# A change to a kernel

A Trainium2 kernel in raw Bass. Each change is traced through the code before it is run; then its result is given, and at the end why.

## The inputs

From the reference program:

~~~python
kernel_name = 'mk_vit_tower_d1_tok_img768_r4_4915f4'
~~~

The reference program's inputs, by name, type and shape:

~~~text
x: float32 [4, 3, 64, 64]
L0_tok_W0: float32 [64, 48]
L0_tok_b0: float32 [64]
L0_tok_W1: float32 [64, 192]
L0_tok_b1: float32 [64]
L0_tok_W2: float32 [64, 768]
L0_tok_b2: float32 [64]
L0_tok_Wf: float32 [192, 192]
L0_tok_bf: float32 [192]
L0_tok_idx0: int32 [4096]
L0_tok_idx1: int32 [1024]
L0_tok_idx2: int32 [256]
L0_attn_W_qkv: float32 [2304, 192]
L0_attn_W_out: float32 [192, 768]
L0_ffn_Wr: float32 [192, 8]
L0_ffn_w1: float32 [8, 192, 768]
L0_ffn_w3: float32 [8, 192, 768]
L0_ffn_w2: float32 [8, 768, 192]
L0_ffn_s1: float32 [192, 768]
L0_ffn_s3: float32 [192, 768]
L0_ffn_s2: float32 [768, 192]
~~~

## The kernel

This version passes the check below. Parts that the changes do not touch are left out, as marked.

~~~python
from contextlib import ExitStack
import numpy as np
import concourse.bass as bass
from concourse import mybir
ALU = mybir.AluOpType
ACT = mybir.ActivationFunctionType
AX = mybir.AxisListType
F32 = mybir.dt.float32
F32R = mybir.dt.float32r
I32 = mybir.dt.int32
P = 128
B = 4
# ... lines 13 to 18 left out
TOK = 256
N = B * TOK
NT = N // P
D = 192
KC = 2
TAIL = D - P
DW = P + 2 * TAIL
PLANES = 3
HEADS = 12
DH = 64
INNER = HEADS * DH
PAIRS = HEADS // 2
AHEAD = PAIRS // 2
LOGIT_GAIN = 8.0
EXPERTS = 8
FF = 768
FM = FF // P
CAP = 320
CT = (P, P, CAP - 2 * P)
SLOTS = EXPERTS * CAP
# ... lines 39 to 42 left out
RW = DW + 2
INIT_ROWS = 5
TRASH = N
LN_EPS = 1e-5
W13 = 2 * FF
def vit_tower(nc, ins, out):
    with ExitStack() as ctx:
        def sem(name):
            return ctx.enter_context(nc.semaphore(name))
        def sb(name, shape, dt=F32, where=ctx):
            return where.enter_context(nc.sbuf_tensor(name, shape, dt))
        slots_in = nc.dram_tensor("slots_in", [SLOTS, RW], F32, kind="Internal").ap()
        bank = ctx.enter_context(nc.psum_tensor("bank", [P, 8, 512], F32))
        ident = sb("ident", [P, P])
        tri = sb("tri", [P, P])
        iota8 = sb("iota8", [P, NT, EXPERTS])
        h = sb("h", [P, NT, D])
        x2_lo = sb("x2_lo", [P, KC, N], F32R)
        raw = sb("raw", [P, 2, KC * W13])
        ws = sb("ws", [P, PLANES, W13], F32R)
        we = sb("we", [P, 2, PLANES, W13], F32R)
        w2s = sb("w2s", [P, FM, D])
        w2e = sb("w2e", [P, 2, FM, D])
        empty = sb("empty", [P, INIT_ROWS, RW])
        token_no = sb("token_no", [P, NT], I32)
        trash_no = sb("trash_no", [P, INIT_ROWS], I32)
        wr_raw = sb("wr_raw", [P, KC, EXPERTS])
        wr = sb("wr", [P, PLANES, EXPERTS], F32R)
# ... lines 71 to 78 left out
        early = ExitStack()
        wq = sb("wq", [P, PLANES, 3 * INNER], F32R, early)
        wo = sb("wo", [P, PAIRS, D], F32, early)
        negmax = sb("negmax", [P, 3, 2], F32, early)
        rowsum = sb("rowsum", [P, 3, 2], F32, early)
        rinv = sb("rinv", [P, 3, 2], F32, early)
        tok = ExitStack()
        idx0 = sb("idx0_s", [P, 2 * GP], I32, tok)
        idx12 = sb("idx12_s", [P, N1 + N2], I32, tok)
        patch_no = sb("patch_no", [P, 8 + 2], F32, tok)
        x12 = sb("x12", [P, X12], F32, tok)
        x12_hi = sb("x12_hi", [P, X12], F32R, tok)
        x12_lo = sb("x12_lo", [P, X12], F32R, tok)
        x2p = sb("x2p", [2 * C2, 2, N2], F32, tok)
        x1p = sb("x1p", [B * C1, N1], F32, tok)
        g0 = sb("g0", [P, 2, GP, B * CH], F32, tok)
        s0 = sb("s0", [P, 2, B, GP * CH], F32, tok)
        s1g = sb("s1g", [P, B, 96], F32, tok)
        s2g = sb("s2g", [P, B, 96], F32, tok)
        w0t = sb("w0t", [GP * CH, EMB], F32, tok)
        w1t = sb("w1t", [96, 2, EMB], F32, tok)
        w2t = sb("w2t", [96, 8, EMB], F32, tok)
        i1m = sb("i1m", [P, 2, 2 * P], F32, tok)
        i2m = sb("i2m", [B * 16, 2, B * P], F32, tok)
        bcat = sb("bcat", [P, 2], F32, tok)
        wft = sb("wft", [P, 2, D], F32, tok)
        x0t = sb("x0t", [GP * CH, 2, B, P], F32, tok)
        x1t = sb("x1t", [96, 2, B, 64], F32, tok)
        x2t = sb("x2t", [96, 8, B, 16], F32, tok)
        o1s = sb("o1s", [P, 2, EMB], F32, tok)
        o2s = sb("o2s", [EMB, EMB], F32, tok)
        cat_a = sb("cat_a", [P, 2, B, P], F32, tok)
        cat_b = sb("cat_b", [EMB + 1, 2, B, P], F32, tok)
        tok.close()
# ... lines 113 to 121 stand in the diff
        ot = sb("ot", [P, PAIRS, TOK], F32, early)
        early.close()
        late = ctx.enter_context(ExitStack())
        xs = sb("xs", [P, 2, NT, RW], F32, late)
        x2_hi = sb("x2_hi", [P, KC, N], F32R, late)
        hs = sb("hs", [P, FM, N], F32, late)
        gate = sb("gate", [P, 2, 512], F32, late)
        rk = sb("rk", [P, 2, NT, 4], F32, late)
        slot = sb("slot", [P, 2, NT], I32, late)
# ... lines 131 to 133 left out
        big = [sb(f"rt{i}", [P, NT, EXPERTS], F32, late) for i in range(5)]
# ... lines 135 to 140 left out
        he = sb("he", [P, FM, CAP], F32, late)
        xd = sb("xd", [P, 2, 3, RW], F32, late)
        wn = sb("wn", [P, 2, 3, 2], F32, late)
        xd_hi = sb("xd_hi", [P, KC, CAP], F32R, late)
        xd_lo = sb("xd_lo", [P, KC, CAP], F32R, late)
        ye = sb("ye", [P, 2, 3, D], F32, late)
        consts_in = sem("consts_in")
        idx_in = sem("idx_in")
        wqkv_in = sem("wqkv_in")
        wo_in = sem("wo_in")
        wr_in = sem("wr_in")
        w2s_in = sem("w2s_in")
        idx12_in, x12_in = sem("idx12_in"), sem("x12_in")
# ... lines 154 to 160 stand in the diff
        slots_empty = sem("slots_empty")
        scattered = sem("scattered")
        out_base = sem("out_base")
        trash_zeroed = sem("trash_zeroed")
        added = [sem("added_0"), sem("added_1")]
        x12_split = sem("x12_split")
        picks = sem("picks")
        picked = sem("picked")
# ... lines 169 to 183 left out
        q_hi_ready = sem("q_hi_ready")
        k_hi_ready = sem("k_hi_ready")
        q_ready = sem("q_ready")
        k_ready = sem("k_ready")
        q_moved = [sem(f"q_moved_{i}") for i in range(AHEAD)]
        k_moved = [sem(f"k_moved_{i}") for i in range(AHEAD)]
# ... lines 190 to 194 left out
        norm_done = sem("norm_done")
# ... lines 196 to 203 left out
        reg_waited = sem("reg_waited")
        raw_split = sem("raw_split")
# ... lines 206 to 232 left out
        onehot = we[:].rearrange("p a c n -> p (a c n)")
        STEPS = ["t2", "o2", "i2_0", "i2_1", "t1", "o1", "t0_0", "a_0", "t0_1a", "a_1a", "t0_1b", "a_1b"]
        STEP = {s: i + 1 for i, s in enumerate(STEPS)}
# ... lines 236 to 242 left out
        def _(sp):
            sp.dma_start(idx0[:], ins["idx0"]).then_inc(idx_in, 16)
            sp.dma_start(idx12[:], ins["idx12"].broadcast_to((P, N1 + N2))).then_inc(idx12_in, 16)
            sp.dma_start(patch_no[:], ins["patch_no"]).then_inc(idx12_in, 16)
            sp.dma_start(x12[:], ins["x12"]).then_inc(x12_in, 16)
            raw_qkv = raw[:].rearrange("p a c -> p (a c)")[:, 0:KC * 3 * INNER]
            for dst, src in ((ident, "ident"), (w2t, "w2t"), (w1t, "w1t"), (w0t, "w0t"), (i1m, "i1m"), (i2m, "i2m"),
                             (bcat, "bcat"), (wft, "wft"), (tri, "tri"), (iota8, "iota8"), (token_no, "token_no"),
                             (trash_no, "trash_no")):
                sp.dma_start(dst[:], ins[src]).then_inc(consts_in, 16)
# ... lines 253 to 277 stand in the diff
                sp.dma_start(xd[:, par, 0:2, :], full).then_inc(xd_in[par], 16)
                sp.dma_start(xd[0:CT[2], par, 2, :], slots_in[bass.ds(e * CAP + 2 * P, CT[2]), :]).then_inc(xd_in[par], 16)
            def load_up(e, par):
                sp.wait_ge(raw_split, e + 2)
                sp.dma_start(raw[:, 1 - par], ins["w13"][bass.ds(e + 2, 1)].rearrange("o p c -> (o p) c")).then_inc(raw_in[1 - par], 16)
            def load_down(e, par):
                sp.wait_ge(ye_done, 3 * e + 3)
                sp.dma_start(w2e[:, par], ins["w2"][bass.ds(e + 2, 1)].rearrange("o p m d -> (o p) m d")).then_inc(w2e_in[par], 16)
            load_slots(0, 0)
            load_slots(1, 1)
            for t in range(NT):
                sp.wait_ge(ys_read, t + 1)
                sp.dma_start(out[t * P:(t + 1) * P], h[:, t]).then_inc(out_base, 16)
            load_up(0, 0)
            sp.wait_ge(xd_lo_ready, 1)
# ... lines 293 to 295 left out
            sp.wait_ge(xd_lo_ready, 2)
            load_slots(3, 1)
            with sp.Fori(1, EXPERTS // 2 - 1) as ee:
                for par in range(2):
                    e = 2 * ee + par
                    load_up(e, par)
                    load_down(e - 1, 1 - par)
                    sp.wait_ge(xd_lo_ready, e + 1)
                    load_slots(e + 2, par)
            load_down(EXPERTS - 3, 1)
        @block.gpsimd
        def _(pool):
            nc.gpsimd.memset(empty[:], 0.0).then_inc(empty_ready, 1)
            pool.wait_ge(idx_in, 16)
            for half in range(2):
                for g in range(GP):
                    c = half * GP + g
                    nc.gpsimd.indirect_dma_start(out=g0[:, half, g, :], out_offset=None, in_=ins["x0"],
# ... lines 314 to 320 stand in the diff
                pool.wait_ge(pool_lo, n + 1)
                nc.gpsimd.tensor_tensor(dst[TAIL:P, 1], src[TAIL:P, W13:2 * W13], dst[TAIL:P, 1].bitcast(F32), ALU.subtract).then_inc(raw_split, 1)
                pool.wait_ge(raw_split, n + 1)
            pool.wait_ge(g0_in[0], 16 * GP)
            pool.wait_ge(g0_in[1], 16 * GP)
            pool.wait_ge(wq_split, 2)
# ... lines 327 to 351 stand in the diff
                if k == 1 and g == 0:
                    pool.wait_ge(xs1_ready, 1)
                for t in range(4 * g, 4 * g + 4):
                    nc.gpsimd.indirect_dma_start(out=slots_in, out_offset=bass.IndirectOffsetOnAxis(ap=slot[:, k, t:t + 1], axis=0),
                                                 in_=xs[:, k, t, :], in_offset=None, bounds_check=SLOTS - 1,
                                                 oob_is_err=False).then_inc(scattered, 16)
            def add_rows(e, par, before=None):
                if before is not None:
                    pool.wait_ge(added[1 - par], before)
                for s, rows in enumerate(CT):
                    pool.wait_ge(ye_copied, 3 * e + s + 1)
                    pool.sem_inc(reg_waited, 1)
                    nc.gpsimd.indirect_dma_start(out=out, out_offset=bass.IndirectOffsetOnAxis(ap=wn[0:rows, par, s, 1:2].bitcast(I32), axis=0),
# ... lines 365 to 384 stand in the diff
            pool.wait_ge(added[1], 48 * EXPERTS // 2)
        @block.tensor
        def _(pe):
            mm = nc.tensor.matmul
            def product(dst, w, x_hi, x_lo):
                mm(dst, w[:, 2], x_hi[:, 0], start=True, stop=False)
                mm(dst, w[:, 0], x_lo[:, 0], start=False, stop=False)
                mm(dst, w[:, 1], x_lo[:, 1], start=False, stop=False)
                mm(dst, w[:, 1], x_hi[:, 1], start=False, stop=False)
                return mm(dst, w[:, 0], x_hi[:, 0], start=False, stop=True)
            def product_by_token(dst, x_hi, x_lo, w):
                mm(dst, x_hi[:, 0], w[:, 2], start=True, stop=False)
                mm(dst, x_lo[:, 0], w[:, 0], start=False, stop=False)
                mm(dst, x_lo[:, 1], w[:, 1], start=False, stop=False)
                mm(dst, x_hi[:, 1], w[:, 1], start=False, stop=False)
                return mm(dst, x_hi[:, 0], w[:, 0], start=False, stop=True)
            pe.wait_ge(x12_split, 2)
            pe.wait_ge(picks, 1)
            for q in range(2):
                for i, part in enumerate((x12_lo, x12_hi)):
                    for k in range(2):
                        at = 8 * B * C1 + (k * B + 2 * q) * C2
                        t = mm(bank[0:2 * C2, 6, q * N2:(q + 1) * N2], part[:, at:at + 2 * C2], onehot[:, 8 * N1 + k * N2:8 * N1 + (k + 1) * N2],
                               start=(i == 0 and k == 0), stop=(i == 1 and k == 1))
            t.then_inc(picked, 1)
# ... lines 410 to 428 left out
            for half in range(2):
                for i, part in enumerate((x12_lo, x12_hi)):
                    for k in range(8):
                        t = mm(bank[0:B * C1, 4 + half, :], part[:, k * B * C1:(k + 1) * B * C1],
                               onehot[:, k * N1 + half * 512:k * N1 + (half + 1) * 512], start=(i == 0 and k == 0), stop=(i == 1 and k == 7))
                t.then_inc(picked, 1)
# ... lines 435 to 450 left out
            for half in range(2):
                for q in range(2):
                    mm(bank[EMB:P, 4 + half, q * TOK:(q + 1) * TOK], o1s[:, q], i1m[:, half], start=True, stop=True)
# ... lines 454 to 461 left out
            def fuse(half, images):
                for b in images:
                    bk, place = FUSED_AT[half][b]
                    dst = bank[:, bk, place * D:(place + 1) * D]
                    mm(dst, cat_a[:, half, b], wft[:, 0], start=True, stop=False)
                    t = mm(dst, cat_b[:, half, b], wft[0:EMB + 1, 1], start=False, stop=True)
# ... lines 468 to 481 left out
            def turn_x(b):
                pe.wait_ge(xn_ready, b + 1)
                for c in range(KC):
                    for half in range(2):
                        t = nc.tensor.transpose(bank[:, 6, c * TOK + half * P:c * TOK + (half + 1) * P],
                                                xn[:, half, c * P:(c + 1) * P], ident[:])
                t.then_inc(xt_done, 1)
            def project(col):
                product(bank[:, 4, 0:TOK], wq[:, :, col:col + P], xt_hi, xt_lo).then_inc(proj_done, 1)
            def project_q(b, p, first=False):
                if not first:
                    pe.wait_ge(k_ready, PAIRS * b + p)
# ... lines 494 to 496 left out
            def project_k(b, p):
                pe.wait_ge(q_ready, PAIRS * b + p + 1)
                project(INNER + p * P)
            def project_v(side, sh, bk):
                cols = slice(2 * INNER + side * (INNER // 2), 2 * INNER + (side + 1) * (INNER // 2))
                rows = slice(sh * P, (sh + 1) * P)
                product_by_token(bank[:, bk, 0:INNER // 2], xt_hi[:, :, rows], xt_lo[:, :, rows], wq[:, :, cols]).then_inc(vproj_done, 1)
            def scores(b, hd):
# ... lines 505 to 512 stand in the diff
                    dst = bank[:, hd % 3, half * TOK:(half + 1) * TOK]
                    rows = qs[:, at, side, half * P:(half + 1) * P]
                    mm(dst, rows, ks[:, at, side, 1], start=True, stop=False)
                    t = mm(dst, rows, ks[:, at, side, 0], start=False, stop=True)
                t.then_inc(scores_done, 1)
            def turn_probs(b, hd):
                u = HEADS * b + hd
                pe.wait_ge(norm_done, u + 1)
                if hd:
                    pe.wait_ge(pt_ready, u)
                for sh in range(2):
                    for half in range(2):
                        t = nc.tensor.transpose(bank[:, 3, sh * TOK + half * P:sh * TOK + (half + 1) * P],
                                                prob[:, hd % 3, half, sh * P:(sh + 1) * P], ident[:])
                t.then_inc(pt_done, 1)
            def values(b, hd):
                u = HEADS * b + hd
# ... lines 530 to 532 left out
                if hd == HEADS // 2:
                    pe.wait_ge(v_ready, 4 * b + 4)
                if hd % 2 == 0 and hd:
                    pe.wait_ge(o_ready, PAIRS * b + hd // 2)
                rows = slice(hd % 2 * DH, (hd % 2 + 1) * DH)
                for sh in range(2):
                    t = mm(bank[rows, 5, 0:TOK], v[:, sh, hd * DH:(hd + 1) * DH], prob_t[:, hd % 2, sh],
                           start=(sh == 0), stop=(sh == 1))
                t.then_inc(pv_done, 1)
            def project_out(b, half, bk):
                pe.wait_ge(o_ready, PAIRS * b + PAIRS)
                project_out_part(half, bk, range(PAIRS)).then_inc(oproj_done, 1)
            turn_x(0)
            pe.wait_ge(tok_copied, STEP["a_1b"])
            fuse(1, (1,))
            pe.wait_ge(wq_split, 2)
            project_q(0, 0, first=True)
            project_v(0, 0, 7)
            project_k(0, 0)
            pe.wait_ge(xt_lo_ready, 1)
            project_v(0, 1, 6)
# ... lines 554 to 561 stand in the diff
            pe.wait_ge(wo_in, 16)
            project_k(0, 2)
            scores(0, 2)
            turn_probs(0, 0)
            def image(b, last, first=False):
                for hd in range(HEADS):
                    if 0 < hd < HEADS - 2:
                        scores(b, hd + 2)
                    elif hd and not last:
                        scores(b + 1, hd + 2 - HEADS)
                    if hd < 2 * AHEAD:
                        (project_k if hd % 2 else project_q)(b, AHEAD + hd // 2)
                    elif hd > 2 * AHEAD and not last:
                        (project_q if hd % 2 else project_k)(b + 1, (hd - 2 * AHEAD - 1) // 2)
                    elif hd > HEADS - 4 and last:
                        turn_x2(hd - (HEADS - 3))
                    if hd == 2 * AHEAD - 1 and not last:
# ... lines 579 to 597 left out
                if not last:
                    project_k(b + 1, AHEAD - 1)
                    scores(b + 1, 2)
                    values(b, HEADS - 1)
                    turn_probs(b + 1, 0)
                else:
                    pe.wait_ge(o_ready, PAIRS * B - 1)
                    project_out_part(0, 4, range(PAIRS - 1))
                    values(b, HEADS - 1)
                    pe.wait_ge(x2_lo_ready, 2)
                    project_out_part(1, 7, range(PAIRS - 1))
                    pe.wait_ge(o_ready, PAIRS * B)
                    project_out_part(0, 4, (PAIRS - 1,)).then_inc(oproj_done, 1)
                    project_out_part(1, 7, (PAIRS - 1,)).then_inc(oproj_done, 1)
            def project_out_part(half, bk, pairs):
                for p in pairs:
                    t = mm(bank[:, bk, 0:D], ot[:, p, half * P:(half + 1) * P], wo[:, p], start=(p == 0), stop=(p == PAIRS - 1))
# ... lines 615 to 630 left out
            def logits(tiles):
                for t in tiles:
                    rows = slice(t * P, (t + 1) * P)
                    x = product_by_token(bank[:, 0, t * EXPERTS:(t + 1) * EXPERTS], x2_hi[:, :, rows], x2_lo[:, :, rows], wr)
                return x
            def hidden(n, weights, m, x_hi, x_lo, cols, w):
                pair = 4 + 2 * (m % 2)
                if not (isinstance(n, int) and n < 2):
                    pe.wait_ge(hid_ready, n - 1)
                for half in range(2):
                    at = half * FF + m * P
# ... lines 642 to 646 left out
            pe.wait_ge(raw_split, 1)
# ... lines 648 to 661 left out
            for src, b0 in ((score, 0), (oh[:, 0], 2)):
                for t in range(NT):
                    x = nc.tensor.transpose(bank[0:EW, b0 + t // 4, t % 4 * P:(t % 4 + 1) * P], src[:, t, :], ident[:])
# ... lines 665 to 669 left out
            def shared_out(t, bk):
                for m in range(FM):
                    x = mm(bank[:, bk, 0:D], hs[:, m, t * P:(t + 1) * P], w2s[:, m], start=(m == 0), stop=(m == FM - 1))
# ... lines 673 to 675 left out
            pe.wait_ge(w2s_in, 16)
            for i in range(2 * NT):
                k, t = divmod(i, NT)
# ... lines 679 to 697 left out
            assert n == len(MSTEPS)
# ... lines 699 to 702 left out
            def turn_slots(e, par, first=False):
# ... lines 704 to 707 left out
                pe.wait_ge(xd_in[par], 32 * (e // 2 + 1) if isinstance(e, int) else 32 * (e_pair[0] + 1))
                for c in range(KC):
                    for s, rows in enumerate(CT):
                        t = nc.tensor.transpose(bank[:, c, s * P:s * P + rows], xd[0:rows, par, s, c * P:(c + 1) * P],
                                                ident[0:rows, 0:rows])
                t.then_inc(xdt_done, 1)
            e_pair = [0]
            def expert(e, par, last):
                pe.wait_ge(xd_lo_ready, e + 1)
                pe.wait_ge(raw_split, e + 2)
                for m in range(FM):
                    hidden(len(MSTEPS) + FM * e + m, we[:, par], m, xd_hi, xd_lo, slice(0, CAP), CAP)
                if not last:
# ... lines 721 to 730 stand in the diff
                        pe.wait_ge(ye_copied, 3 * e + s - 1)
                    for m in range(FM):
                        t = mm(bank[0:rows, 2 + (3 * par + s) % 2, 0:D], he[:, m, s * P:s * P + rows], w2e[:, par, m],
                               start=(m == 0), stop=(m == FM - 1))
                    t.then_inc(ye_done, 1)
            turn_slots(0, 0, first=True)
            e_pair_now = [0]
            expert(0, 0, False)
            expert(1, 1, False)
            with pe.Fori(1, EXPERTS // 2 - 1) as ee:
                e_pair[0] = ee
                e_pair_now[0] = ee
                expert(2 * ee, 0, False)
                expert(2 * ee + 1, 1, False)
            e_pair[0] = e_pair_now[0] = EXPERTS // 2 - 1
            expert(EXPERTS - 2, 0, False)
            expert(EXPERTS - 1, 1, True)
        @block.scalar
        def _(sc):
            fn = nc.scalar.activation
# ... lines 751 to 755 left out
            def grouped_rows(dst, src, g):
                return fn(dst.rearrange("p b (g c) -> p g b c", g=g), src.rearrange("p (g b c) -> p g b c", g=g, b=dst.shape[1]), ACT.Copy)
            sc.wait_ge(picked, 1)
            fn(x2p[:].rearrange("p q n -> p (q n)"), bank[0:2 * C2, 6, :], ACT.Copy).then_inc(picked_copied, 1)
# ... lines 760 to 763 left out
            copied("t2", lambda: fn(x2t[:].rearrange("p g b t -> p b g t"), bank[0:96, 0, :].rearrange("p (b g t) -> p b g t", b=B, g=8), ACT.Copy))
            copied("o2", lambda: fn(o2s[:], bank[0:EMB, 2, 0:EMB], ACT.Copy))
            sc.wait_ge(consts_in, 16 * 12)
            for half in range(2):
                copied(f"i2_{half}", lambda: fn(cat_b[0:EMB, half].rearrange("p b t -> p (b t)"), bank[0:EMB, 6 + half, :],
                                                ACT.Identity, bias=bcat[0:EMB, 1:2]))
            for half in range(2):
                sc.wait_ge(picked, 2 + half)
                fn(x1p[:, half * 512:(half + 1) * 512], bank[0:B * C1, 4 + half, :], ACT.Copy).then_inc(picked_copied, 1)
            sc.wait_ge(turned, 2)
            grouped_rows(s1g[:], bank[:, 0, 0:8 * B * C1], 8).then_inc(grouped, 1)
            copied("t1", lambda: fn(x1t[:].rearrange("p c b t -> p b c t"), bank[0:96, 1, :].rearrange("p (b c t) -> p b c t", b=B, c=2), ACT.Copy))
            copied("o1", lambda: fn(o1s[:].rearrange("p q e -> p (q e)"), bank[:, 3, 0:2 * EMB], ACT.Copy))
            def copy_half(step, half, first, end):
                copied(step, lambda: fn(x0t[:, half, first:end].rearrange("p b t -> p (b t)"), bank[0:GP * CH, half, first * P:end * P], ACT.Copy))
            def copy_level_0(step, half, first, end):
                copied(step, lambda: fn(cat_a[:, half, first:end].rearrange("p b t -> p (b t)"), bank[:, 4 + half, first * P:end * P],
                                        ACT.Identity, bias=bcat[:, 0:1]))
            def copy_h(n, half, b, images):
                bk, place = FUSED_AT[half][b]
                sc.wait_ge(fused, n)
                fn(h[:].rearrange("p (b i) d -> p i b d", i=2)[:, half, b:b + images],
                   bank[:, bk, place * D:(place + images) * D].rearrange("p (b d) -> p b d", b=images), ACT.Copy).then_inc(h_in, 1)
            copy_half("t0_0", 0, 0, B)
            copy_level_0("a_0", 0, 0, B)
            copy_h(1, 0, 0, 2)
            copy_half("t0_1a", 1, 0, 1)
            copy_level_0("a_1a", 1, 0, 1)
            copy_h(2, 1, 0, 1)
            copy_half("t0_1b", 1, 1, B)
            copy_h(3, 0, 2, 2)
            copy_level_0("a_1b", 1, 1, B)
# ... lines 796 to 813 stand in the diff
            def exps(b, hd):
                sc.wait_ge(max_ready, HEADS * b + hd + 1)
                at = hd % 3
                for half in range(2):
                    last = fn(prob[:, at, half], bank[:, at, half * TOK:(half + 1) * TOK], ACT.Exp,
                              bias=negmax[:, at, half:half + 1], accum_out=rowsum[:, at, half:half + 1])
                last.then_inc(exp_done, 1)
            def copy_probs(b, hd):
                u = HEADS * b + hd
# ... lines 823 to 825 left out
                fn(prob_t[:, hd % 2].rearrange("p s t -> p (s t)"), bank[:, 3, :], ACT.Copy).then_inc(pt_ready, 1)
            def copy_o(b, p):
                sc.wait_ge(pv_done, HEADS * b + 2 * p + 2)
                fn(ot[:, p], bank[:, 5, 0:TOK], ACT.Copy).then_inc(o_ready, 1)
# ... lines 830 to 844 left out
            def image(b, last):
                for hd in range(HEADS):
                    if hd < 2 * AHEAD:
                        (copy_k if hd % 2 else copy_q)(b, AHEAD + hd // 2)
                    elif hd > 2 * AHEAD and not last:
                        (copy_q if hd % 2 else copy_k)(b + 1, (hd - 2 * AHEAD - 1) // 2)
                    if 0 < hd < HEADS - 2:
                        exps(b, hd + 2)
                    elif hd and not last:
                        exps(b + 1, hd + 2 - HEADS)
                    if hd > HEADS - 4 and last:
                        copy_x2(hd - (HEADS - 3))
                    if hd == 2 * AHEAD - 1 and not last:
                        sc.wait_ge(proj_done, HEADS * (b + 1))
# ... lines 859 to 867 left out
                    if hd == 9 and not last:
                        sc.wait_ge(pv_done, HEADS * b + HEADS // 2)
# ... lines 870 to 878 left out
            def copy_x2(q):
                sc.wait_ge(x2t_done, q + 1)
                fn(x2_hi[:, :, q * TOK:(q + 1) * TOK], bank[:, X2_BANK[q], :].rearrange("p (c t) -> p c t", c=KC), ACT.Copy).then_inc(x2_hi_ready, 1)
# ... lines 882 to 884 left out
            def silu(n, m, w):
# ... lines 886 to 888 left out
                fn(gate[:, m % 2, 0:w], bank[:, 4 + 2 * (m % 2), 0:w], ACT.Silu).then_inc(gate_ready, 1)
            for n in range(NPRE):
                silu(n, MSTEPS[n][1], SHARED_CHUNK)
                if n == 1:
                    copy_x2(3)
                    sc.wait_ge(xn2_ready, NT)
                    fn(xs[:, 1, :, 0:DW], xs[:, 0, :, 0:DW], ACT.Copy).then_inc(xs1_ready, 1)
                if n == 2:
                    sc.wait_ge(lsh_ready, 1)
                    fn(big[1][:], big[0][:], ACT.Exp).then_inc(ex_ready, 1)
            sc.wait_ge(late_zeroed, 4)
            sc.wait_ge(sct_done, 1)
            fn(sc_t[0:EW], bank[0:EW, 0:2, :].rearrange("p a c -> p (a c)"), ACT.Copy).then_inc(sct_copied, 1)
            sc.wait_ge(sct_done, 2)
            fn(oh_t[0:EW, 0], bank[0:EW, 2:4, :].rearrange("p a c -> p (a c)"), ACT.Copy).then_inc(sct_copied, 1)
            sc.wait_ge(sct_done, 3)
            fn(oh_t[0:EW, 1], bank[0:EW, 0:2, :].rearrange("p a c -> p (a c)"), ACT.Copy).then_inc(sct_copied, 1)
            for n in range(NPRE, len(MSTEPS)):
                silu(n, MSTEPS[n][1], SHARED_CHUNK)
            def split_slots(e):
                sc.wait_ge(xdt_done, e + 1)
                fn(xd_hi[:], bank[:, 0:KC, 0:CAP], ACT.Copy).then_inc(xd_hi_ready, 1)
            def copy_out(e, par, stored=None):
                if stored is not None:
                    sc.wait_ge(added[par], stored)
                for s, rows in enumerate(CT):
                    sc.wait_ge(ye_done, 3 * e + s + 1)
                    fn(ye[0:rows, par, s], bank[0:rows, 2 + (3 * par + s) % 2, 0:D], ACT.Copy,
                       scale=wn[0:rows, par, s, 0:1]).then_inc(ye_copied, 1)
# ... lines 918 to 932 left out
        def _(vec):
            ts, tt, stt = nc.vector.tensor_scalar, nc.vector.tensor_tensor, nc.vector.scalar_tensor_tensor
# ... lines 935 to 944 left out
            tt(x12_lo[:], x12[:], x12_hi[:].bitcast(F32), ALU.subtract).then_inc(x12_split, 1)
# ... lines 946 to 953 left out
            def split_lo(src, dst, cols, signal):
                tt(dst[:, 2, cols], src[:, 0, cols], dst[:, 0, cols].bitcast(F32), ALU.subtract)
                tt(dst[TAIL:P, 1, cols], src[TAIL:P, 1, cols], dst[TAIL:P, 1, cols].bitcast(F32), ALU.subtract).then_inc(signal, 1)
            vec.wait_ge(wr_in, 16)
            nc.vector.tensor_copy(wr[:, 0:KC], wr_raw[:]).then_inc(wr_split, 1)
            vec.wait_ge(wr_split, 1)
            split_lo(wr_raw, wr, slice(0, EXPERTS), wr_split)
            vec.wait_ge(empty_ready, 1)
            vec.wait_ge(consts_in, 16 * 12)
            nc.vector.tensor_copy(empty[:, :, DW + 1].bitcast(I32), trash_no[:]).then_inc(empty_ready, 1)
            raw_qkv = raw[:].rearrange("p a c -> p (a c)")[:, 0:KC * 3 * INNER].rearrange("p (c n) -> p c n", c=KC)
            vec.wait_ge(wqkv_in, 16)
            nc.vector.tensor_copy(wq[:, 0:KC], raw_qkv).then_inc(wq_split, 1)
            vec.wait_ge(wq_split, 1)
            split_lo(raw_qkv, wq, slice(0, 3 * INNER), wq_split)
# ... lines 969 to 972 left out
            def inv_std(m, a, n):
                cols = slice(a, a + n)
                var, y, t, half_v = ve[:, cols], rstd[:, cols], nt1[:, cols], hv[:, cols]
                newton = [lambda: tt(t, y, y, ALU.mult), lambda: tt(t, t, half_v, ALU.mult), lambda: stt(y, t, 1.5, y, ALU.add, ALU.mult)]
                return [lambda: ts(var, m[:, cols, 1], LN_EPS, None, ALU.add),
                        lambda: ts(y.bitcast(I32), var.bitcast(I32), 1, None, ALU.arith_shift_right),
                        lambda: ts(y.bitcast(I32), y.bitcast(I32), -1.0, RSQRT_START, ALU.mult, ALU.add),
                        lambda: ts(half_v, var, -0.5, None, ALU.mult)] + 3 * newton
# ... lines 981 to 1002 left out
            def normalize(b):
                for half in range(2):
                    t = 2 * b + half
                    m = mv[:, bass.ds(t, 1), 0]
                    r = rstd[:, bass.ds(t, 1)]
                    for to, cols in ((slice(0, D), slice(0, D)), (slice(D, DW), slice(P, D))):
                        x = ts(xn[:, half, to], h[:, bass.ds(t, 1), cols].rearrange("p o d -> p (o d)"), m, r, ALU.subtract, ALU.mult)
                x.then_inc(xn_ready, 1)
            def rest_x(b):
                vec.wait_ge(xt_hi_ready, b + 1)
                tt(xt_lo[:].rearrange("p c t -> p (c t)"), bank[:, 6, :], xt_hi[:].rearrange("p c t -> p (c t)").bitcast(F32),
                   ALU.subtract).then_inc(xt_lo_ready, 1)
# ... lines 1015 to 1029 stand in the diff
                                        negate=True).then_inc(max_ready, 1)
            def head_norm(b, hd):
                vec.wait_ge(exp_done, HEADS * b + hd + 1)
                at = hd % 3
                step(nc.vector.reciprocal(rinv[:, at], rowsum[:, at]))
                for half in range(2):
                    x = ts(prob[:, at, half], prob[:, at, half], rinv[:, at, half:half + 1], None, ALU.mult)
                x.then_inc(norm_done, 1)
            normalize(0)
            rest_x(0)
# ... lines 1040 to 1047 stand in the diff
            rest_k(0, 2)
            head_max(0, 2)
            head_norm(0, 1)
            def add_heads(b, half, bk):
                vec.wait_ge(oproj_done, 2 * b + half + 1)
                ht = h[:, bass.ds(2 * b + half, 1)].rearrange("p o d -> p (o d)")
                st = stats2[:, bass.ds(2 * b + half, 1)].rearrange("p o d -> p (o d)")
                tt(ht, bank[:, bk, 0:D], ht, ALU.add).then_inc(resid_done, 1)
                vec.wait_ge(resid_done, 2 * b + half + 1)
                step(nc.vector.bn_stats(st, ht))
            def image(b, last, first=False):
# ... lines 1059 to 1064 left out
                for hd in range(HEADS):
                    if 0 < hd < HEADS - 2:
                        head_max(b, hd + 2)
                    elif hd and not last:
                        head_max(b + 1, hd + 2 - HEADS)
                    tick(2)
                    if 0 < hd < HEADS - 1:
# ... lines 1072 to 1075 left out
                    if hd < 2 * AHEAD:
                        (rest_k if hd % 2 else rest_q)(b, AHEAD + hd // 2)
                    elif hd > 2 * AHEAD and not last:
                        (rest_q if hd % 2 else rest_k)(b + 1, (hd - 2 * AHEAD - 1) // 2)
# ... lines 1080 to 1085 left out
                    if hd == 3 and not last:
                        if first:
                            assert not chain
# ... lines 1089 to 1092 left out
                    if hd == 2 * AHEAD - 1 and not last:
                        rest_x(b + 1)
                    if hd == 8 and last:
                        assert not chain
                        settle()
                        vec.wait_ge(proj_done, HEADS * B)
                    if HEADS - 4 <= hd < HEADS - 1 and last:
                        for t in range(2):
                            normalize_2(2 * (hd - (HEADS - 4)) + t)
                    if hd > HEADS - 4 and last:
                        rest_x2(hd - (HEADS - 3))
# ... lines 1104 to 1113 left out
            def normalize_2(t):
                ts(xs[:, 0, t, 0:D], h[:, t], mv2[:, t, 0:1], rstd[:, t:t + 1], ALU.subtract, ALU.mult)
                ts(xs[:, 0, t, D:DW], h[:, t, P:D], mv2[:, t, 0:1], rstd[:, t:t + 1], ALU.subtract, ALU.mult).then_inc(xn2_ready, 1)
            def rest_x2(q):
                vec.wait_ge(x2_hi_ready, q + 1)
                cols = slice(q * TOK, (q + 1) * TOK)
                tt(x2_lo[:, :, cols], bank[:, X2_BANK[q], :].rearrange("p (c t) -> p c t", c=KC), x2_hi[:, :, cols].bitcast(F32),
                   ALU.subtract).then_inc(x2_lo_ready, 1)
# ... lines 1122 to 1137 left out
            def mul_hidden(n, m, dst, w):
                vec.wait_ge(gate_ready, n + 1)
                tt(dst, gate[:, m % 2, 0:w], bank[:, 5 + 2 * (m % 2), 0:w], ALU.mult).then_inc(hid_ready, 1)
            done = [0]
# ... lines 1142 to 1160 left out
            tt(ls, lg, wide(m1), ALU.subtract).then_inc(lsh_ready, 1)
# ... lines 1162 to 1189 left out
            stt(score[:, :, 0:EXPERTS], tmp8, -1.0, ls, ALU.add, ALU.add).then_inc(topk_ready, 1)
# ... lines 1191 to 1195 left out
            tt(sc_t[32:EW], bank[32:EW, 0:2, :].rearrange("p a c -> p (a c)"), sc_t[32:EW].bitcast(F32),
               ALU.subtract).then_inc(sc_lo_ready, 1)
            def add_shared(t, bk):
                vec.wait_ge(ys_done, t + 1)
                tt(h[:, t], bank[:, bk, 0:D], h[:, t], ALU.add).then_inc(ys_read, 1)
            n_group = 0
            for i in range(2 * NT):
                k, t = divmod(i, NT)
                b0 = 2 - 2 * (i % 2)
                rows = bank[:, b0:b0 + 2, :].rearrange("p a c -> p (a c)")
# ... lines 1206 to 1220 left out
                if t % 4 == 3:
# ... lines 1222 to 1227 left out
                    tt(slot[:, k, g], s, base[:, k, g], ALU.add).then_inc(slot_ready, 1)
# ... lines 1229 to 1233 left out
            def rest_slots(e, par, added_before=None):
# ... lines 1235 to 1239 left out
                tt(xd_lo[:], bank[:, 0:KC, 0:CAP], xd_hi[:].bitcast(F32), ALU.subtract).then_inc(xd_lo_ready, 1)
            def next_lo(e, par, m):
                w = W13 // (FM // 2)
                cols = slice(m // 2 * w, (m // 2 + 1) * w)
                src, dst = raw[:, par].rearrange("p (c n) -> p c n", c=KC), we[:, 1 - par]
# ... lines 1245 to 1248 left out
                else:
                    x = tt(dst[TAIL:P, 1, cols], src[TAIL:P, 1, cols], dst[TAIL:P, 1, cols].bitcast(F32), ALU.subtract)
                    if m == FM - 1:
                        x.then_inc(raw_split, 1)
# ... lines 1253 to 1279 left out
def _layout(x, W0, b0, W1, b1, W2, b2, Wf, bf, idx0, idx1, idx2, Wqkv, Wout, Wr, w1, w3, w2, s1, s3, s2):
# ... lines 1281 to 1310 left out
    rows = np.arange(P * INIT_ROWS).reshape(P, INIT_ROWS)
# ... lines 1312 to 1327 left out
def kernel(x, L0_tok_W0, L0_tok_b0, L0_tok_W1, L0_tok_b1, L0_tok_W2, L0_tok_b2, L0_tok_Wf, L0_tok_bf,
# ... lines 1329 to 1337 left out
    ins = {k: nc.dram_tensor(f"in_{k}", a.shape, mybir.dt.from_np(a.dtype), kind="ExternalInput").ap() for k, a in arrays.items()}
# ... lines 1339 to 1342 left out
~~~

## The check

Each version is built for the chip and then run in the instruction-level simulator with its race detector on. The run must end, and the outputs must be finite and agree with the reference within bounds. A version can fail by a data race, a semaphore race, a deadlock, NaN or inf, wrong values, a read of memory that it has not written, or a refusal by the build. The simulator fills memory that was never written with NaN and refuses most reads of bytes that still belong to an earlier tile.

## Change 1, to the kernel above

~~~diff
--- before.py
+++ after.py
@@ -113,9 +113,10 @@
         xn = sb("xn", [P, 2, DW], F32, early)
         xt_hi = sb("xt_hi", [P, KC, TOK], F32R, early)
         xt_lo = sb("xt_lo", [P, KC, TOK], F32R, early)
+        q_parts = sb("q_parts", [P, AHEAD, 2, TOK], F32R, early)
+        k_parts = sb("k_parts", [P, AHEAD, 2, TOK], F32R, early)
         qs = sb("qs", [P, AHEAD, 2, TOK], F32R, early)
         ks = sb("ks", [P, AHEAD, 2, 2, TOK], F32R, early)
-        q_lo = sb("q_lo", [P, AHEAD, TOK], F32R, early)
         v = sb("v", [P, 2, INNER], F32, early)
         prob = sb("prob", [P, 3, 2, TOK], F32, early)
         prob_t = sb("prob_t", [P, 2, 2, TOK], F32, early)
@@ -154,7 +155,6 @@
         g0_in = [sem("g0_in_half0"), sem("g0_in_half1")]
         first_raw_in = [sem("first_raw_in_0"), sem("first_raw_in_1")]
         raw_in = [sem("raw_in_0"), sem("raw_in_1")]
-        first_w2e_in = sem("first_w2e_in")
         w2e_in = [sem("w2e_in_0"), sem("w2e_in_1")]
         xd_in = [sem("xd_in_0"), sem("xd_in_1")]
         empty_ready = sem("empty_ready")
@@ -253,25 +253,33 @@
             sp.dma_start(wr_raw[:], ins["wr"]).then_inc(wr_in, 16)
             sp.dma_start(raw_qkv, ins["wqkv"]).then_inc(wqkv_in, 16)
             sp.dma_start(wo[:], ins["wo"]).then_inc(wo_in, 16)
-            def move_q(b, p):
-                at = p % AHEAD
-                sp.wait_ge(q_ready, PAIRS * b + p + 1)
-                sp.dma_start(qs[DH:P, at, 0].bitcast(F32), q_lo[0:DH, at].bitcast(F32)).then_inc(q_moved[at], 16)
-                sp.dma_start(qs[0:DH, at, 1].bitcast(F32), q_lo[DH:P, at].bitcast(F32)).then_inc(q_moved[at], 16)
-            def move_k(b, p):
-                at = p % AHEAD
-                sp.wait_ge(k_ready, PAIRS * b + p + 1)
-                sp.dma_start(ks[DH:P, at, 0].bitcast(F32), ks[0:DH, at, 0].bitcast(F32)).then_inc(k_moved[at], 16)
-                sp.dma_start(ks[0:DH, at, 1].bitcast(F32), ks[DH:P, at, 1].bitcast(F32)).then_inc(k_moved[at], 16)
-            def move(b, pairs):
+            def move_q(b, pairs):
                 for p in pairs:
-                    move_q(b, p)
-                    move_k(b, p)
-            move(0, range(AHEAD))
-            with sp.Fori(0, B - 1) as b:
-                move(b, range(AHEAD, PAIRS))
-                move(b + 1, range(AHEAD))
-            move(B - 1, range(AHEAD, PAIRS))
+                    at = p % AHEAD
+                    sp.wait_ge(q_ready, PAIRS * b + p + 1)
+                    for side, rows in enumerate((slice(0, DH), slice(DH, P))):
+                        for part, to in enumerate((slice(0, DH), slice(DH, P))):
+                            sp.dma_start(qs[to, at, side].bitcast(F32), q_parts[rows, at, part].bitcast(F32)).then_inc(q_moved[at], 16)
+            pieces = [(raw[:, 0, q * W13 // 2:(q + 1) * W13 // 2], ins["w13"][1][:, q * W13 // 2:(q + 1) * W13 // 2], raw_in[0])
+                      for q in range(2 * KC)]
+            pieces += [(w2s[:], ins["w2"][EXPERTS], w2s_in)] + [(w2e[:, e], ins["w2"][e], w2e_in[e]) for e in range(2)]
+            rows = slots_in.rearrange("(q p r) d -> q p (r d)", p=P, r=INIT_ROWS)
+            zeros = empty[:].rearrange("p r d -> p (r d)")
+            pieces += [(rows[q], zeros, slots_empty) for q in range(SLOTS // (P * INIT_ROWS))]
+            pieces += [(out[TRASH:TRASH + CAP].rearrange("(p r) d -> p r d", r=INIT_ROWS), empty[0:CAP // INIT_ROWS, :, 0:D], trash_zeroed)]
+            assert len(pieces) <= 2 * PAIRS
+            move_q(0, range(AHEAD))
+            sp.wait_ge(empty_ready, 2)
+            sp.wait_ge(raw_split, 1)
+            for p in range(PAIRS):
+                image_after, pair = divmod(AHEAD + p, PAIRS)
+                move_q(image_after, (pair,))
+                for dst, src, landed in pieces[2 * p:2 * p + 2]:
+                    sp.dma_start(dst, src).then_inc(landed, 16)
+            with sp.Fori(1, B - 1) as b:
+                move_q(b, range(AHEAD, PAIRS))
+                move_q(b + 1, range(AHEAD))
+            move_q(B - 1, range(AHEAD, PAIRS))
             sp.wait_ge(scattered, 16 * 2 * NT)
             def load_slots(e, par):
                 full = slots_in[bass.ds(e * CAP, 2 * P), :].rearrange("(t p) d -> p t d", p=P)
@@ -314,7 +322,10 @@
                                                  in_offset=bass.IndirectOffsetOnAxis(ap=idx0[:, c:c + 1], axis=0)).then_inc(g0_in[half], 16)
             def split(n, dst):
                 src = raw[:, n % 2]
-                pool.wait_ge(first_raw_in[n % 2], 16 if n < 2 else 16 * (1 + 2 * KC))
+                if n < 2:
+                    pool.wait_ge(first_raw_in[n], 16)
+                else:
+                    pool.wait_ge(raw_in[0], 16 * 2 * KC)
                 nc.gpsimd.tensor_scalar(dst[:, 0:2].rearrange("p c n -> p (c n)"), src, 1.0, 0.0, ALU.mult, ALU.add).then_inc(pool_hi, 1)
                 pool.wait_ge(pool_hi, n + 1)
                 nc.gpsimd.tensor_tensor(dst[:, 2], src[:, 0:W13], dst[:, 0].bitcast(F32), ALU.subtract).then_inc(pool_lo, 1)
@@ -327,25 +338,20 @@
             nc.gpsimd.dma_start(raw[:, 0], ins["w13"][EXPERTS]).then_inc(first_raw_in[0], 16)
             nc.gpsimd.dma_start(raw[:, 1], ins["w13"][0]).then_inc(first_raw_in[1], 16)
             split(0, ws[:])
-            pool.wait_ge(picked, 3)
-            split(1, we[:, 0])
-            pieces = [(raw[:, 0, q * W13 // 2:(q + 1) * W13 // 2], ins["w13"][1][:, q * W13 // 2:(q + 1) * W13 // 2], first_raw_in[0])
-                      for q in range(2 * KC)]
-            pieces += [(w2s[:], ins["w2"][EXPERTS], w2s_in)] + [(w2e[:, e], ins["w2"][e], first_w2e_in) for e in range(2)]
-            rows = slots_in.rearrange("(q p r) d -> q p (r d)", p=P, r=INIT_ROWS)
-            zeros = empty[:].rearrange("p r d -> p (r d)")
-            pieces += [(rows[q], zeros, slots_empty) for q in range(SLOTS // (P * INIT_ROWS))]
-            pieces += [(out[TRASH:TRASH + CAP].rearrange("(p r) d -> p r d", r=INIT_ROWS), empty[0:CAP // INIT_ROWS, :, 0:D], trash_zeroed)]
-            pool.wait_ge(empty_ready, 2)
-            for i, (dst, src, landed) in enumerate(pieces):
-                pool.wait_ge(norm_done, HEADS + 2 * i)
-                nc.gpsimd.dma_start(dst, src).then_inc(landed, 16)
-            split(2, we[:, 1])
+            with pool.Fori(0, B * PAIRS // AHEAD) as g:
+                for at in range(AHEAD):
+                    pool.wait_ge(k_ready, AHEAD * g + at + 1)
+                    pool.sem_inc(reg_waited, 1)
+                    for side, rows in enumerate((slice(0, DH), slice(DH, P))):
+                        for to in (slice(0, DH), slice(DH, P)):
+                            nc.gpsimd.dma_start(ks[to, at, side].bitcast(F32), k_parts[rows, at].bitcast(F32)).then_inc(k_moved[at], 16)
             pool.wait_ge(resid_done, NT)
             nc.gpsimd.memset(oh[:], 0.0).then_inc(late_zeroed, 1)
             nc.gpsimd.memset(score[:], 0.0).then_inc(late_zeroed, 1)
             nc.gpsimd.memset(sc_t[:].bitcast(F32), 0.0).then_inc(late_zeroed, 1)
             nc.gpsimd.memset(oh_t[:].bitcast(F32), 0.0).then_inc(late_zeroed, 1)
+            split(1, we[:, 0])
+            split(2, we[:, 1])
             pool.wait_ge(slots_empty, 16 * SLOTS // (P * INIT_ROWS))
             for i, (k, g) in enumerate(GROUPS):
                 pool.wait_ge(slot_ready, i + 1)
@@ -365,20 +371,20 @@
                                                  in_=ye[0:rows, par, s, :], in_offset=None,
                                                  compute_op=ALU.add).then_inc(added[par], 16)
             def next_hi(e, par, landed):
-                pool.wait_ge(raw_in[1 - par], 16 * landed)
+                pool.wait_ge(raw_in[1 - par], landed)
                 pool.wait_ge(gu_done, len(MSTEPS) + FM * e + FM)
                 pool.sem_inc(reg_waited, 1)
                 nc.gpsimd.tensor_scalar(we[:, par, 0:2].rearrange("p c n -> p (c n)"), raw[:, 1 - par], 1.0, 0.0, ALU.mult, ALU.add).then_inc(pool_hi, 1)
-            next_hi(0, 0, 1)
+            next_hi(0, 0, 16)
             pool.wait_ge(trash_zeroed, 16)
             pool.wait_ge(out_base, 16 * NT)
             add_rows(0, 0)
-            next_hi(1, 1, 1)
+            next_hi(1, 1, 16 * (2 * KC + 1))
             add_rows(1, 1, 48)
             with pool.Fori(1, EXPERTS // 2 - 1) as ee:
-                next_hi(2 * ee, 0, ee + 1)
+                next_hi(2 * ee, 0, 16 * (ee + 1))
                 add_rows(2 * ee, 0, 48 * ee)
-                next_hi(2 * ee + 1, 1, ee + 1)
+                next_hi(2 * ee + 1, 1, 16 * (ee + 2 * KC + 1))
                 add_rows(2 * ee + 1, 1, 48 * (ee + 1))
             add_rows(EXPERTS - 2, 0, 48 * (EXPERTS // 2 - 1))
             add_rows(EXPERTS - 1, 1, 48 * EXPERTS // 2)
@@ -505,8 +511,8 @@
                 u = HEADS * b + hd
                 p, at, side = hd // 2, hd // 2 % AHEAD, hd % 2
                 if side == 0:
-                    pe.wait_ge(q_moved[at], 32 * (2 * b + p // AHEAD + 1))
-                    pe.wait_ge(k_moved[at], 32 * (2 * b + p // AHEAD + 1))
+                    pe.wait_ge(q_moved[at], 64 * (2 * b + p // AHEAD + 1))
+                    pe.wait_ge(k_moved[at], 64 * (2 * b + p // AHEAD + 1))
                 if hd >= 3:
                     pe.wait_ge(exp_done, u - 2)
                 for half in range(2):
@@ -554,8 +560,8 @@
             project_q(0, 1)
             pe.wait_ge(h_in, 3)
             fuse(1, (2, 3))
+            scores(0, 0)
             project_k(0, 1)
-            scores(0, 0)
             project_q(0, 2)
             pe.wait_ge(h_in, 5)
             scores(0, 1)
@@ -721,10 +727,7 @@
                     if par == 1:
                         e_pair[0] = e_pair[0] + 1
                     turn_slots(e + 1, 1 - par)
-                if isinstance(e, int) and e < 2:
-                    pe.wait_ge(first_w2e_in, 32)
-                else:
-                    pe.wait_ge(w2e_in[par], 16 * e_pair_now[0])
+                pe.wait_ge(w2e_in[par], 16 * (e_pair_now[0] + 1))
                 pe.wait_ge(hid_ready, len(MSTEPS) + FM * e + FM)
                 for s, rows in enumerate(CT):
                     if not (isinstance(e, int) and 3 * e + s < 2):
@@ -796,18 +799,15 @@
             def copy_x(b):
                 sc.wait_ge(xt_done, b + 1)
                 fn(xt_hi[:].rearrange("p c t -> p (c t)"), bank[:, 6, :], ACT.Copy).then_inc(xt_hi_ready, 1)
-            def hi_parts(b, p, n, dst, scale, done):
+            def hi_part(b, p, n, parts, scale, done):
                 sc.wait_ge(proj_done, HEADS * b + n)
                 if not (isinstance(b, int) and b == 0 and p < AHEAD):
                     sc.wait_ge(scores_done, HEADS * b + 2 * (p - AHEAD) + 2)
-                fn(dst[0], bank[0:DH, 4, 0:TOK], ACT.Copy, scale=scale)
-                fn(dst[1], bank[DH:P, 4, 0:TOK], ACT.Copy, scale=scale).then_inc(done, 1)
+                fn(parts[:, p % AHEAD, 0], bank[:, 4, 0:TOK], ACT.Copy, scale=scale).then_inc(done, 1)
             def copy_q(b, p):
-                at = p % AHEAD
-                hi_parts(b, p, 2 * p + 1, (qs[0:DH, at, 0], qs[DH:P, at, 1]), LOGIT_GAIN, q_hi_ready)
+                hi_part(b, p, 2 * p + 1, q_parts, LOGIT_GAIN, q_hi_ready)
             def copy_k(b, p):
-                at = p % AHEAD
-                hi_parts(b, p, 2 * p + 2, (ks[0:DH, at, 0, 0], ks[DH:P, at, 1, 0]), 1.0, k_hi_ready)
+                hi_part(b, p, 2 * p + 2, k_parts, 1.0, k_hi_ready)
             def copy_v(n, side, sh, bk):
                 sc.wait_ge(vproj_done, n)
                 fn(v[:, sh, side * (INNER // 2):(side + 1) * (INNER // 2)], bank[:, bk, 0:INNER // 2], ACT.Copy).then_inc(v_ready, 1)
@@ -1015,15 +1015,11 @@
             def rest_q(b, p):
                 at = p % AHEAD
                 vec.wait_ge(q_hi_ready, PAIRS * b + p + 1)
-                for side, rows in enumerate((slice(0, DH), slice(DH, P))):
-                    x = stt(q_lo[rows, at], bank[rows, 4, 0:TOK], LOGIT_GAIN, qs[rows, at, side].bitcast(F32), ALU.mult, ALU.subtract)
-                x.then_inc(q_ready, 1)
+                stt(q_parts[:, at, 1], bank[:, 4, 0:TOK], LOGIT_GAIN, q_parts[:, at, 0].bitcast(F32), ALU.mult, ALU.subtract).then_inc(q_ready, 1)
             def rest_k(b, p):
                 at = p % AHEAD
                 vec.wait_ge(k_hi_ready, PAIRS * b + p + 1)
-                for side, rows in enumerate((slice(0, DH), slice(DH, P))):
-                    x = tt(ks[rows, at, side, 1], bank[rows, 4, 0:TOK], ks[rows, at, side, 0].bitcast(F32), ALU.subtract)
-                x.then_inc(k_ready, 1)
+                tt(k_parts[:, at, 1], bank[:, 4, 0:TOK], k_parts[:, at, 0].bitcast(F32), ALU.subtract).then_inc(k_ready, 1)
             def head_max(b, hd):
                 vec.wait_ge(scores_done, HEADS * b + hd + 1)
                 nc.vector.tensor_reduce(negmax[:, hd % 3], bank[:, hd % 3, :].rearrange("p (h s) -> p h s", h=2), AX.X, ALU.max,
@@ -1040,8 +1036,8 @@
             rest_q(0, 0)
             rest_k(0, 0)
             rest_q(0, 1)
+            head_max(0, 0)
             rest_k(0, 1)
-            head_max(0, 0)
             rest_q(0, 2)
             head_max(0, 1)
             head_norm(0, 0)
~~~

### Trace

1. The diff, hunk by hunk.
   - SBUF, `early`: adds `q_parts` and `k_parts` ([P, 3, 2, 256]) ahead of `qs`, and drops `q_lo`.
   - Semaphores: drops `first_w2e_in`.
   - SP: four DMAs per Q pair out of `q_parts`. The K moves leave SP, and the twelve `pieces` arrive.
   - Pool: `split` waits on `raw_in[0]`; a Fori moves K; `split(1)` and `split(2)` come after `resid_done`; the `next_hi` thresholds change.
   - PE: 64 per pair in `scores`, `scores(0, 0)` moved up, new `w2e_in` wait.
   - Scalar: one full-height `hi_part`.
   - Vector: full-height `rest_q` and `rest_k`, `head_max(0, 0)` moved up.

2. Layout of Q and K. `qs[to, at, side]` takes `q_parts[rows, at, part]`: partitions 0-63 hold hi and 64-127 hold lo. `ks[to, at, side]` takes both planes of `k_parts[rows, at]`, so each half holds hi at 0 and lo at 1. `mm(dst, rows, ks[..., 1])` then `ks[..., 0]` sums (hi+lo)·lo + (hi+lo)·hi. The value is right. All operands are bitcast to F32, so no DMA casts.

3. Counts. Each pair gives 4 × 16 = 64 on `q_moved[at]` and on `k_moved[at]`. Pair (0,0) waits 64, pair (0,3) waits 128, pair (3,5) waits 64·(6+1+1) = 512, and slot 2 sees 8 pairs: 512. The Pool loop has 8 trips: g=0 waits 1, 2, 3; g=4 waits 13 to 15; g=7 waits 22 to 24; `k_ready` ends at 24. SP covers (0,0-2), then (0,3-5) and (1,0-2), then b=1 and b=2, then (3,3-5): 24 pairs, in order.

4. Can `q_parts` be overwritten while a DMA still reads it? `hi_part` waits `scores_done` of the pair three earlier, and those scores waited for the full 64 on both semaphores. The Trainium skill (DMA page) says that only the full increment means all data landed. The next move into `qs` or `ks` follows `q_ready` or `k_ready`, which follow the same `scores_done`. Closed. No two rounds of one slot are in flight together, so no increment fills another's wait.

5. Pieces: 4 + 1 + 2 + 2560/640 = 4, + 1 = 12, which meets the assert. The `raw[:, 0]` writes follow `raw_split >= 1`, the end of `split(0)`. `zeros` follows `empty_ready >= 2`. `slots_empty` reaches 64 as waited.
   - `raw_in[0]`: 64 from pieces; `load_up(1, 1)` brings 80; `next_hi(1, 1, 80)` matches; ee=1 waits 96.
   - `raw_in[1]`: 16, then 32 at ee=1.
   - `w2e_in[par]`: 16 for experts 0 and 1, then 32.
   The `load_up(1, 1)` increment needs `raw_split >= 3`, after the 64 wait. Closed.

6. Moved splits: `split(1, we[:, 0])` overwrites `onehot`. The wait `picked, 3` is gone, but `resid_done, NT` follows `oproj_done` from PE, whose picking matmuls come earlier in its stream. MATMULs finish in order. Closed. `load_up(0, 0)` and `expert(0)` need `raw_split` 2, and nothing before `resid_done` does.

7. Deadlock at the start? PE issues `scores(0, 0)` after `project_k(0, 0)`. It needs K moved by Pool, which first finishes `split(0)`, fed by `wq_split` and DMAs only. Vector then takes `head_max(0, 0)` before `rest_k(0, 1)`. `project_k(0, 1)` waits only for `q_ready` 2, already given. `raw_split` on SP comes from Pool, which does not wait on SP's later moves. No cycle in the printed lines.

8. Space, in bytes. Printed permanent tensors: 114,684. `wq`, `wo` and the three small ones: 32,328. After `tok`: 6144 (xn, xt) + 6144 + 6144 + 6144 (qs) + 12288 + 6144 (v) + 6144 + 4096 + 6144 (ot) = 59,392. Sum 206,404 against about 212,992, with lines 71 to 78 left out. No overflow is shown.

9. These tensors reuse the bytes of `tok`, and the net growth moves everything behind `q_parts`. What do they cover now? Counting from the start of `tok`: constants follow from shapes: N1=1024, N2=256, C1=12, C2=48, GP·CH=48, EMB=64. `idx0` to `x12_lo` end at 14,504; `x2p`, `x1p` at 20,648; `g0`, `s0`, `s1g`, `s2g` at 26,792; `w0t`, `w1t`, `w2t` at 29,608; `i1m`, `i2m`, `bcat` at 35,760; `wft` at 37,296; `x0t`, `x1t`, `x2t`, `o1s`, `o2s` at 46,256; `cat_a` at 50,352; `cat_b` at 54,448.
   New `early`: `q_parts` 6144, `k_parts` 12288, `qs` 18432, `ks` 24576, `v` 36864, `prob` 43008, `prob_t` 49152.

10. Late readers of `tok` are `fuse(1, (2, 3))`: `wft`, `cat_a`, `cat_b`. Writers before it in time:
   - `ks` slot 0 is 24,576 to 28,672, below `wft`. Slots 1 and 2 follow `project_k(0, 1)` and `project_k(0, 2)`, both after that fuse on PE. Closed.
   - `prob` slot 0 ends at 45,056, and `exps(0, 0)` follows `scores(0, 0)`, after the fuse. Closed.
   - `v` starts at 36,864, while `wft` runs to 37,296. `copy_v` for side 0, token half 0 writes 36,864 to 38,400, thus 432 bytes of `wft[:, 1]`. Before the change `v` began at 27,648 and ended at 33,792, clear of `wft`.

11. What orders that write? `copy_v` waits only `vproj_done, n`. `project_v(0, 0, 7)` stands on PE before `project_k(0, 0)`, `project_q(0, 1)` and `fuse(1, (2, 3))`. So its signal comes before the fuse reads `wft[0:EMB + 1, 1]`. The scalar call sits in lines 830 to 844, left out. It would be safe only behind the fifth `copy_h` or a later signal. None of the printed waits of `copy_v` does that. Padding of small tensors would move `wft` up by some tens of bytes and keep the overlap.

12. Weighing. Moves, counts, thresholds and start order close. What stays is the Scalar write of `v` against the PE read of `wft`, an overlap made by the 9,216 bytes that now stand before `v`. It depends on the unseen place of the scalar call. On the printed waits nothing orders the two, so a race over reused SBUF bytes is forecast, with considerable doubt.

Verdict before the run: it fails with a data race (chance of passing: 46 in 100).

### Result

The version read memory that it had not written, or went out of bounds.

~~~text
RuntimeError: Attempt to read data for sbuf tensor wft (id: 52) accessed memory that's potentially conflicting with
  - v (line 53, 
~~~

## Trying a fix

Steps 10 and 11 found this fault: the message names `wft` as the tensor read and `v` as the conflicting one, and is cut after "line 53,". The repair must keep `v` off `wft` before `fuse(1, (2, 3))`; swapping `ks` and `v` needs no wait or space.

~~~diff
--- before.py
+++ after.py
@@ -117,6 +117,6 @@
         k_parts = sb("k_parts", [P, AHEAD, 2, TOK], F32R, early)
         qs = sb("qs", [P, AHEAD, 2, TOK], F32R, early)
+        v = sb("v", [P, 2, INNER], F32, early)
         ks = sb("ks", [P, AHEAD, 2, 2, TOK], F32R, early)
-        v = sb("v", [P, 2, INNER], F32, early)
         prob = sb("prob", [P, 3, 2, TOK], F32, early)
         prob_t = sb("prob_t", [P, 2, 2, TOK], F32, early)
~~~

`v` now takes 24,576 to 30,720 and slot 0 of `ks` 30,720 to 34,816, both below `wft` at about 35,800. Slot 1 crosses `wft`, but its DMAs follow `project_k(0, 1)`, which stands after the last fuse. The total and the start of `prob` stay. The risk left is a second fault: `scores(0, 0)` now writes bank 0 before the `h_in, 5` wait, and the banks in `FUSED_AT` are not printed. Chance of passing: 75 in 100.

The patched version passed the check.

The run confirms that swapping `ks` and `v` removes the refused read; the patched version was not run on a chip. The patch cures the fault with no added wait or byte, and gives up no part of the change. The forecast says that `scores(0, 0)` "now writes bank 0 before the `h_in, 5` wait"; it stood before that wait already, and only moved ahead of `project_k(0, 1)`. As before the change, distance alone keeps `v` off `wft`, so another shift of the layout can bring the fault back.

## Why change 1 failed

The deciding rule is the check's own: it refuses most reads of bytes that another tile has taken. Before the change only distance protected these lines, for `v` ended about 2,000 bytes below `wft`. `prob` did reach `wft`, but its writes waited for scores that PE issues after the fuse. By the code a chip would be harmed too when the copy lands first, since the fuse would multiply by values of `v`.

The trace in hindsight. Steps 9 to 11 reached the right pair and the right lines, and the verdict of a failure was right. The wrong step is 12, "a race over reused SBUF bytes is forecast". It assumed that nothing orders the two accesses. The check states that the simulator "refuses most reads of bytes that still belong to an earlier tile", and the result fits that, with the names in the other order: `wft` was read after `v` had taken the bytes.

Step 11 stopped short of asking which access comes first. On PE, `project_q` waits `k_ready` unless `first`, so `project_q(0, 1)`, ahead of the fuse, waits for Scalar's and Vector's work on K, while `vproj_done` was raised before `project_k(0, 0)`. That makes the write of `v` before the read likely, though not certain from the printed lines.

Step 9 says that the constants "follow from shapes"; several are inferences that the results support. The counts in steps 3, 5 and 8 hold.

To carry over. When a change grows, adds or moves tensors that reuse the bytes of a closed `ExitStack`, lay out both sets by offset and find the last access of each old tensor under a new writer. The new write must be ordered after that access. If the write comes first, the check can refuse the old tensor's read, as it did here.
